# A change to a kernel

A Trainium2 kernel in raw Bass. Each change is traced through the code before it is run; then its result is given, and at the end why.

## The inputs

From the reference program:

~~~python
kernel_name = 'mk_adaln_d2_jaxref_r8_9b3cc8'
~~~

The reference program's inputs, by name, type and shape:

~~~text
L0_attn_x: float32 [4, 1024, 128]
L0_attn_Wq: float32 [128, 128]
L0_attn_Wk: float32 [128, 128]
L0_attn_Wv: float32 [256, 128]
L0_attn_Wg: float32 [256, 128]
L0_attn_Wo: float32 [128, 256]
L0_attn_gnorm_w: float32 [64]
L0_ffn_Wm: float32 [128, 128]
L0_ffn_bm: float32 [128]
L0_ffn_expert_emb: float32 [16, 16]
L0_ffn_W1: float32 [16, 16, 64]
L0_ffn_b1: float32 [16, 64]
L0_ffn_W2: float32 [16, 64, 16]
L0_ffn_b2: float32 [16, 16]
L0_ffn_Wo: float32 [128, 128]
L0_ffn_bo: float32 [128]
L0_c: float32 [4, 128]
L0_wmod: float32 [128, 768]
L1_attn_Q: float32 [64, 128, 16]
L1_attn_K: float32 [64, 128, 16]
L1_attn_V: float32 [64, 128, 16]
L1_attn_W: float32 [128, 64, 16]
L1_ffn_w_gate: float32 [352, 128]
L1_ffn_w_up: float32 [352, 128]
L1_ffn_w_down: float32 [128, 352]
L1_c: float32 [4, 128]
L1_wmod: float32 [128, 768]
~~~

## The kernel

This version passes the check below. Parts that the changes do not touch are left out, as marked.

~~~python
from contextlib import ExitStack
import concourse.bass as bass
from concourse import mybir
F32 = mybir.dt.float32
BF16 = mybir.dt.bfloat16
U32 = mybir.dt.uint32
ALU = mybir.AluOpType
ACT = mybir.ActivationFunctionType
AX_X = mybir.AxisListType.X
ds = bass.ds
B, T, D = 4, 1024, 128
P = 128
TB = T // P
NT = B * TB
GT = 4
GW = GT * P
NG = TB // GT
EPS = 1e-5
RH, RK, RV = 4, 32, 64
RVW = RH * RV
GH, HD, NE, NI = 8, 16, 16, 64
EP = NE // 2
HW = NE * HD // 2
X_PART = (0, 0, 1, 1, 0, 2)
W_PART = (0, 1, 0, 1, 2, 0)
KX = len(X_PART) * HD
KST = KX + 3
AH, AD = 16, 64
AP = AH // 2
FI = 352
FC = (128, 128, 96)
QB = 16
ROUND = 0.5 * 1.5 * 2.0 ** 23
BELOW_HALF = 1.0 - 2.0 ** -23
BIG = 1e30
ONE = 1
def columns(*items):
    at, where = 0, {}
    for name, width in items:
        where[name] = (at, width)
        at += width
    return where, at
CONSTS, CW = columns(("ident", P), ("chunk_decay", 1), ("gnorm", 1), ("causal", P), ("rank", NE), ("pick", 2 * 32),
                     ("b2", 2), ("bm", 1))
R_CONSTS, RCW = columns(("cos", T), ("sin", T), ("decay_mask", RH * P), ("q_decay", P), ("k_decay", P),
                        ("head_block", RVW))
def freed(base, k, ring):
    return base + max(k - ring + 1, 0)
def block_model_kernel(nc, io, out, stop=4):
    ctx = ExitStack()
    with ctx:
        def sem(name):
            return ctx.enter_context(nc.semaphore(name))
        def sems(prefix, names):
            return {n: sem(prefix + n) for n in names.split()}
        def sb(name, shape, dt=F32):
            return ctx.enter_context(nc.sbuf_tensor(name, shape, dt))
        banks = ctx.enter_context(nc.psum_tensor("banks", [P, 8, 512], F32))
# ... lines 59 to 71 left out
        ARENA = 43500
        arena = sb("arena", [P, ARENA])
        class Carver:
            def __init__(self, at=0):
                self.at = at
# ... lines 77 to 90 left out
        def cst(name):
            at, width = CONSTS[name]
            return const[:, at:at + width]
# ... lines 94 to 98 left out
        hT = carve(NG, GW)
        PHASE = carve.at
# ... lines 101 to 105 left out
        OVER = carve.at
# ... lines 107 to 152 left out
        FW = GT * FI
# ... lines 154 to 191 left out
        delta = carve(2, D)
        assert carve.at <= W1_AT, carve.at
        def rcst(name):
            at, width = R_CONSTS[name]
            return r_const[:, at:at + width]
        parts_dram = nc.dram_tensor("parts_dram", (2 * B, P, 3, GW), BF16).ap()
        wT_dram = nc.dram_tensor("wT_dram", (2 * B, P, GW), F32).ap()
# ... lines 199 to 205 left out
        rstd_ready = sem("rstd_ready")
# ... lines 207 to 219 left out
            def __init__(self, eng, chain_sem):
                self.eng, self.sem, self.base, self.k = eng, chain_sem, 0, 0
            def at(self, base):
                self.base, self.k = base, 0
            def link(self, ins):
                ins.then_inc(self.sem, 1)
                self.k += 1
                self.eng.wait_ge(self.sem, self.base + self.k)
        def bank(n):
            return banks[:, n, :]
        def apart(eng):
            eng.sem_inc(kept_apart, 1)
        def rstd_of_batch(pool, phase, b):
            n = phase * B + b
            cols = ds(b * TB, TB)
            pool.wait_ge(stats_ready, n + 1)
            apart(pool)
            pool.tensor_tensor(rstd[:, cols], meanvar[:, cols, 1], eps[:, :], ALU.add).then_inc(var_ready, 1)
            pool.wait_ge(var_ready, n + 1)
            apart(pool)
            pool.tensor_tensor(rstd[:, cols], rstd[:, cols], minus_half[:, :], ALU.pow).then_inc(rstd_ready, 1)
        def norm_group(dve, phase, sg, b, g):
            if g == 0:
                dve.wait_ge(rstd_ready, phase * B + b + 1)
            dve.wait_ge(sg["xnT"], ONE + freed(NG * b, g, NG))
            for k in range(GT):
                tile = b * TB + g * GT + k
                dve.tensor_scalar(xn[:, g, k, :], x[:, ds(tile, 1), :], meanvar[:, ds(tile, 1), 0],
                                  rstd[:, ds(tile, 1)], ALU.subtract, ALU.mult).then_inc(sg["xn"], 1)
        def transpose_group(pe, sg, b, g, to):
            for k in range(GT):
                pe.wait_ge(sg["xn"], ONE + TB * b + GT * g + k + 1)
                last = pe.transpose(bank(to)[:, k * P:(k + 1) * P], xn[:, g, k, :], ident)
            last.then_inc(sg["xnT"], 1)
        def modulate_group(act, sg, b, g, layer, shift, scale, frm):
            act.wait_ge(sg["xnT"], ONE + NG * b + g + 1)
            apart(act)
            act.activation(hT[:, g, :], bank(frm), ACT.Identity, scale=mod_cols[:, layer, scale, ds(b, 1)],
                           bias=mod_cols[:, layer, shift, ds(b, 1)]).then_inc(sg["hT"], 1)
        def keep_stats(dve, sg, b):
            dve.wait_ge(sg["mv"], ONE + TB * b + TB)
            apart(dve)
            dve.tensor_copy(meanvar[:, ds(TB * b, TB), :], tile_meanvar[:, :, :]).then_inc(stats_ready, 1)
        def update_tile(dve, sg, n, tile, gated, t):
            dve.wait_ge(sg["delta"], ONE + n + 1)
            dve.tensor_tensor(x[:, ds(tile, 1), :], x[:, ds(tile, 1), :], gated, ALU.add).then_inc(sg["x"], 1)
            dve.wait_ge(sg["x"], ONE + n + 1)
            apart(dve)
            dve.bn_stats(tile_stats[:, t, :], x[:, ds(tile, 1), :]).then_inc(sg["bn"], 1)
            dve.wait_ge(sg["bn"], ONE + n + 1)
            apart(dve)
            dve.bn_aggr(tile_meanvar[:, t, :], tile_stats[:, t, :]).then_inc(sg["mv"], 1)
        ROUTE_STEPS = 14
        def split(dve, to, rest, frm, done, base):
            chain = Chain(dve, done)
            chain.at(ONE + base)
            chain.link(dve.tensor_copy(to[:, 0, :], frm))
            chain.link(dve.tensor_tensor(rest, frm, to[:, 0, :], ALU.subtract))
            chain.link(dve.tensor_copy(to[:, 1, :], rest))
            chain.link(dve.tensor_tensor(to[:, 2, :], rest, to[:, 1, :], ALU.subtract))
        def route_group(dve, chain, b, g):
            def by(a):
                return a.rearrange("p (n e) -> p n e", e=NE)
            n = GT * GH
            R = {k: by(v[:, g, :]) for k, v in route.items()}
            m = {k: v[:, g, :] for k, v in small.items()}
            W = {k: v.unsqueeze(2).broadcast_to([P, n, NE]) for k, v in m.items()}
# ... lines 287 to 289 left out
            chain.link(dve.tensor_reduce(m["max1"], logits, AX_X, ALU.max))
            dve.wait_ge(e["exp"], ONE + NG * b)
            dve.tensor_tensor(R["l0"], logits, W["max1"], ALU.subtract).then_inc(e["l0"], 1)
            dve.wait_ge(e["l0"], ONE + NG * b + g + 1)
# ... lines 294 to 302 left out
            chain.link(dve.tensor_tensor(R["one2"], R["one1"], R["one2"], ALU.add))
            dve.wait_ge(e["exp"], ONE + NG * b + g + 1)
            chain.link(dve.tensor_reduce(m["sum"], R["e"], AX_X, ALU.add))
            chain.link(dve.reciprocal(m["inv"], m["sum"]))
            chain.link(dve.tensor_tensor(R["one2"], R["one2"], R["e"], ALU.mult))
            dve.tensor_tensor(R["w"], R["one2"], W["inv"], ALU.mult).then_inc(e["w"], 1)
        QUANT_STEPS = 9
        def quantise(dve, chain, to, frm, width):
            def by(v):
                return v.rearrange("p (n q) -> p n q", q=QB)
            def small(v):
                return v[:, 0:width // QB]
            def wide(v):
                return v[:, 0:width // QB].unsqueeze(2).broadcast_to([P, width // QB, QB])
# ... lines 317 to 325 left out
            chain.link(dve.tensor_tensor(by(to), by(xs), wide(q_scale), ALU.mult))
        def update_group(dve, sg, frm, n, b, g, layer, row, last=False):
            group = ds(TB * b + GT * g, GT)
            gates = mod_rows[:, ds(layer * B + b, 1), row, :].broadcast_to([P, GT, D])
            dve.tensor_tensor(delta_g[:, :, :], frm.rearrange("p (k d) -> p k d", k=GT), gates, ALU.mult).then_inc(sg["delta"], 1)
            dve.wait_ge(sg["delta"], ONE + n + 1)
            dve.tensor_tensor(x[:, group, :], x[:, group, :], delta_g[:, :, :], ALU.add).then_inc(sg["x"], 1)
            dve.wait_ge(sg["x"], ONE + n + 1)
            apart(dve)
            if last:
                return
            for k in range(GT):
                dve.bn_stats(tile_stats[:, GT * g + k, :], x[:, ds(TB * b + GT * g + k, 1), :]).then_inc(sg["bn"], 1)
            dve.wait_ge(sg["bn"], ONE + GT * n + GT)
            apart(dve)
            for k in range(GT):
                dve.bn_aggr(tile_meanvar[:, GT * g + k, :], tile_stats[:, GT * g + k, :]).then_inc(sg["mv"], 1)
            if g == NG - 1:
                keep_stats(dve, sg, b)
        PIECES_BEFORE = [sum(2 * (1 + k // GT) for k in range(i)) for i in range(TB + 1)]
        PIECES = PIECES_BEFORE[TB]
        def take_turned(eng, n, i, hh, prev):
            done = a[("even", "odd")[hh]]
            for half in range(1 + i // GT):
                w = min(GW, (i + 1) * P - half * GW)
                eng.wait_ge(a["pT"], ONE + PIECES * n + PIECES_BEFORE[i] + 2 * half + hh + 1)
                if half == 0:
                    eng.wait_ge(a["pv"], ONE + TB * n + i - 1 + (i == 0 and not prev))
                to = probsT[:, 2 * (i % 2) + hh, half * GW:half * GW + w]
                if hh == 0:
                    eng.tensor_copy(to, bank(4)[:, 0:w]).then_inc(done, 1)
                else:
                    eng.activation(to, bank(5)[:, 0:w], ACT.Copy).then_inc(done, 1)
        PROJECTIONS = (("q", 0), ("k", 0), ("q", 1), ("k", 1), ("v", 0), ("v", 1))
        TAKEN_BY_SCALAR = (0, 2, 4)
        AHEAD = ((TB - 2, 0), (TB - 2, 1), (TB - 2, 2), (TB - 1, 0), (TB - 1, 2))
        def take_projection(eng, n, parity, m, frm):
            name, g = PROJECTIONS[m]
            eng.wait_ge(a["proj"], ONE + len(PROJECTIONS) * n + m + 1)
            to = {"q": q_pair[:, parity, g * GW:(g + 1) * GW], "k": k_pair[:, parity, g * GW:(g + 1) * GW],
                  "v": v_pair[:, parity, g * GT:(g + 1) * GT, :].rearrange("p t v -> p (t v)")}[name]
            if m in TAKEN_BY_SCALAR:
                eng.activation(to, bank(frm), ACT.Copy, scale=1.0 / (2 * AD) if name == "q" else 1.0).then_inc(a[name + "_sb"], 1)
            else:
                eng.tensor_copy(to, bank(frm)).then_inc(a[name + "_sb"], 1)
        def pairs_of_batch(eng, b, pair):
            pair(AP * b, 0, 0, False, 0)
            with eng.Fori(0, AP // 2 - 1) as i:
                pair(AP * b + 2 * i + 1, 2 * i + 1, 1, True, i + 1)
                pair(AP * b + 2 * i + 2, 2 * i + 2, 0, True, i + 1)
            pair(AP * b + AP - 1, AP - 1, 1, True, None)
        @block.sync
        def _(sp):
# ... lines 379 to 415 left out
                def widen(c2, c):
                    by_expert = wT_dram[ds(c, 1)].rearrange("o (n e) t -> e (o n) t", e=NE // 2)
                    for x8 in range(NE // 2):
                        sp.dma_start(w_wide[x8 * HD:(x8 + 1) * HD, c2, :, :],
                                     by_expert[x8:x8 + 1].broadcast_to([HD, 2 * GH, GW])).then_inc(e[f"wide{c2}"], 16)
# ... lines 421 to 429 left out
            if stop >= 3:
                sp.wait_ge(e["x"], ONE + NG * B)
                sp.dma_start(w_z, io["wz"]).then_inc(a["wz"], 16)
                def load_pair(p, parity):
                    sp.dma_start(w_qkv[:, parity, :, :], io["qkv"][ds(p, 1)].rearrange("o c n d -> (o c) n d")).then_inc(a[f"w{parity}"], 16)
# ... lines 435 to 443 left out
                with sp.Fori(0, B) as b:
                    with sp.Fori(0, AP // 2 - 1) as i:
                        for parity in range(2):
                            sp.wait_ge(a["proj"], ONE + len(PROJECTIONS) * (AP * b + 2 * i + parity + 1))
                            load_pair(2 * i + parity + 2, parity)
                    for parity in range(2):
                        sp.wait_ge(a["proj"], ONE + len(PROJECTIONS) * (AP * b + AP - 2 + parity + 1))
                        load_pair(parity, parity)
                for parity in range(2):
                    sp.wait_ge(a[f"w{parity}"], ONE + 16 * (AP // 2 * B + 1))
                sp.sem_inc(f["free"], 1)
            if stop >= 4:
# ... lines 456 to 473 left out
        def _(pool):
# ... lines 475 to 506 left out
                    if 2 <= step:
                        t, s = step - 2, step % 2
                        pool.wait_ge(r["norm"], ONE + TB * b + t + 1)
                        pool.wait_ge(r["gatedT"], ONE + freed(TB * b, t, 2))
                        pool.tensor_tensor(o_gated[:, s, :], o_norm[:, s, :], gate[:, t, :], ALU.mult).then_inc(r["gated"], 1)
            if stop >= 2:
                pool.wait_ge(r["x"], ONE + NT)
                pool.memset(stack[KX:KX + 3, :, :, :], 1.0).then_inc(e["ones"], 1)
                pool.wait_ge(e["ones"], ONE + 1)
                pool.memset(ones[0:1, :], 1.0).then_inc(e["ones"], 1)
                pool.wait_ge(e["ones"], ONE + 2)
                with pool.Fori(0, B) as b:
                    rstd_of_batch(pool, 1, b)
            if stop >= 3:
                with pool.Fori(0, B) as b:
                    rstd_of_batch(pool, 2, b)
                pool.wait_ge(e["x"], ONE + NG * B)
                pool.memset(w_raw, 0.0).then_inc(f["zero"], 1)
            if stop >= 4:
# ... lines 526 to 528 left out
        def _(act):
# ... lines 530 to 574 left out
            if stop >= 2:
                with act.Fori(0, B) as b:
# ... lines 577 to 584 left out
                    for g in range(NG):
                        act.wait_ge(e["l0"], ONE + NG * b + g + 1)
                        act.activation(route["e"][:, g, :], route["l0"][:, g, :], ACT.Exp).then_inc(e["exp"], 1)
                    for g in range(NG):
                        act.wait_ge(e["wT"], ONE + NG * b + g + 1)
                        act.wait_ge(e[f"wT_out{g}"], ONE + 16 * b)
                        act.activation(wT[:, g, :], bank(5 + g), ACT.Copy).then_inc(e["wT_sbuf"], 1)
                act.wait_ge(e["w"], ONE + NG * B)
                act.activation(gelu_first[:, :], minus_half[:, 0:1], ACT.Gelu).then_inc(e["first"], 1)
                with act.Fori(0, NG * B) as c:
                    with act.Fori(0, GH) as j:
# ... lines 596 to 598 left out
                            act.activation(hidden[:, u, :], banks[:, 2 * (u % 2):2 * (u % 2) + 2, :].rearrange("p n t -> p (n t)"),
                                           ACT.Gelu).then_inc(e["gelu"], 1)
                    act.wait_ge(e["comb"], ONE + c + 1)
                    act.wait_ge(e["out"], ONE + c)
                    act.activation(combT, bank(6), ACT.Copy).then_inc(e["combT"], 1)
            if stop >= 3:
                with act.Fori(0, B) as b:
                    for g in range(NG):
                        modulate_group(act, a, b, g, 1, 0, 1, g)
                    def take_y(n, p, half):
                        act.wait_ge(a["pv"], ONE + TB * n + GT * half + GT)
                        apart(act)
                        act.activation(yT[:, ds(p, 1), half * GW:(half + 1) * GW].rearrange("p o t -> p (o t)"), bank(6 + half),
                                       ACT.Copy).then_inc(a["y"], 1)
                    def pair(n, p, parity, prev, next_turn):
                        for step in range(TB):
                            for hh in range(2):
                                u = 2 * step + hh
                                w = (step + 1) * P
                                act.wait_ge(a["max"], ONE + 2 * TB * n + u + 1)
                                turned = PIECES_BEFORE[step - 1] if step else (PIECES_BEFORE[TB - 1] - PIECES if prev else 0)
                                act.wait_ge(a["pT"], ONE + PIECES * n + turned)
                                act.activation(probs[:, 2 * (step % 2) + hh, 0:w], banks[:, 2 * hh:2 * hh + 2, :].rearrange("p n t -> p (n t)")[:, 0:w],
                                               ACT.Exp, bias=neg_max[:, u:u + 1], accum_out=denom[:, u:u + 1]).then_inc(a["exp"], 1)
                            if next_turn is not None and step == TB - 2:
                                take_projection(act, n + 1, 1 - parity, 0, 6)
                            if step:
                                take_turned(act, n, step - 1, 1, prev)
                            elif prev:
                                take_turned(act, n - 1, TB - 1, 1, True)
                            if prev and step == 1:
                                take_y(n - 1, p - 1, 1)
                            if step == GT + 1:
                                take_y(n, p, 0)
                            if next_turn is not None and step >= TB - 2:
                                take_projection(act, n + 1, 1 - parity, 2 * (step - TB + 3), 6)
                        if next_turn is None:
                            take_turned(act, n, TB - 1, 1, True)
                            take_y(n, p, 1)
                    act.wait_ge(a["z"], ONE + 2 * b)
                    for m in TAKEN_BY_SCALAR:
                        take_projection(act, AP * b, 0, m, 2 + m)
                    pairs_of_batch(act, b, pair)
            if stop >= 4:
                for n, (to, width) in enumerate(((gateT, 3 * P), (upT, 3 * P))):
                    act.wait_ge(f["wT"], ONE + n + 1)
                    act.activation(to, bank(n)[:, 0:width], ACT.Copy).then_inc(f["wT_sb"], 1)
                act.wait_ge(f["wT"], ONE + 3)
                act.activation(downT[:, 0:2, :], bank(2)[:, 0:2 * P].rearrange("p (c n) -> p c n", c=2), ACT.Copy).then_inc(f["wT_sb"], 1)
                act.activation(downT[0:FC[2], 2, :], bank(2)[0:FC[2], 2 * P:3 * P], ACT.Copy).then_inc(f["wT_sb"], 1)
                def take_rows(b, g):
                    act.wait_ge(f["rows_qT"], ONE + NG * b + g + 1)
                    act.wait_ge(f["up"], ONE + TB * b)
                    act.activation(rows_qT[:, g, :], bank(0), ACT.Copy).then_inc(f["x_sb"], 1)
                def gate_tanh(b, g, tiles):
                    for k in tiles:
                        act.wait_ge(f["up"], ONE + TB * b + GT * g + k + 1)
                        act.wait_ge(f["gated"], ONE + freed(TB * b, GT * g + k, 2))
                        act.activation(f_tanh[:, k % 2, :], bank(1 + 2 * (k % 2))[:, 0:FI], ACT.Tanh, scale=0.5).then_inc(f["tanh"], 1)
                def take_hidden(b, g):
                    for k in range(GT):
                        act.wait_ge(f["hT"], ONE + TB * b + GT * g + k + 1)
                        act.wait_ge(f["out"], ONE + freed(TB * b, GT * g + k, 2))
                        act.activation(f_quantT[:, k % 2, 0:2, :], bank(5 + k % 2)[:, 0:2 * P].rearrange("p (c n) -> p c n", c=2), ACT.Copy).then_inc(f["h_sb"], 1)
                        act.activation(f_quantT[0:FC[2], k % 2, 2, :], bank(5 + k % 2)[0:FC[2], 2 * P:3 * P], ACT.Copy).then_inc(f["h_sb"], 1)
# ... lines 664 to 679 left out
        def _(pe):
# ... lines 681 to 696 left out
            with pe.Fori(0, B) as b:
                for g in range(NG):
                    pe.wait_ge(r["hT"], ONE + NG * b + g)
                    if g == 0:
                        pe.wait_ge(r["delta"], ONE + TB * b)
                        pe.wait_ge(r["dstate_read"], ONE + TB * b)
                        pe.wait_ge(r["norm"], ONE + TB * b)
                    transpose_group(pe, r, b, g, 0)
                    pe.wait_ge(r["hT"], ONE + NG * b + g + 1)
                    for m in range(8):
                        pe.wait_ge(r["proj_read"], ONE + freed(16 * b, 8 * g + m, 2))
# ... lines 708 to 757 left out
            if stop >= 2:
                pe.wait_ge(loaded["experts"], 16 * 7)
                pe.wait_ge(r["delta"], ONE + NT)
                with pe.Fori(0, B) as b:
                    for g in range(NG):
                        pe.wait_ge(e["hT"], ONE + NG * b + g)
                        transpose_group(pe, e, b, g, 0)
                        pe.wait_ge(e["hT"], ONE + NG * b + g + 1)
                        pe.wait_ge(e["t"], ONE + freed(NG * b, g, 2))
                        pe.matmul(bank(1 + g), wm, hT[:, g, :], start=True, stop=True).then_inc(e["wm"], 1)
                    for g in range(NG):
                        pe.wait_ge(e["t"], ONE + NG * b + g + 1)
# ... lines 770 to 781 left out
                pe.wait_ge(e["wT_sbuf"], ONE + NG * B)
                pe.wait_ge(e["spread"], ONE + 16 * len(X_PART) * NG * B)
                pe.sem_inc(e["gelu"], 2)
                pe.sem_inc(e["mm2"], 2)
# ... lines 786 to 789 left out
                def hidden_unit(cj, u):
                    pe.wait_ge(e["gelu"], ONE + 4 * cj + u + 1)
                    for n in range(2):
                        pair = 2 * u + n
                        last = pe.matmul(bank(2 * (u % 2) + n), w1_stack[0:KST, pair * P:(pair + 1) * P],
                                         stack_flat[0:KST, ds(cj, 1), :].rearrange("k o t -> k (o t)"), start=True, stop=True)
                    last.then_inc(e["hid"], 1)
                def outputs(cj, half):
                    pe.wait_ge(e["gelu"], ONE + 2 + 4 * cj + 2 * half + 2)
                    pe.wait_ge(e["z"], ONE + 2 * cj + half + 1)
                    for n in range(4):
                        last = pe.matmul(bank(4 + half)[32 * n:32 * n + 32, :], w2_pairs[:, 4 * half + n, :],
                                         hidden[:, 2 * half + n // 2, n % 2 * GW:(n % 2 + 1) * GW], start=True, stop=True)
                    last.then_inc(e["mm2"], 1)
                def head_group(cj, last=False):
                    for half in range(2):
                        if not (last and half):
                            for u in range(2):
                                hidden_unit(cj + half, (2 * (1 - half)) + u)
                        outputs(cj, half)
                stack_flat = stack.rearrange("p c j t -> p (c j) t")
                def combine(c, c2):
# ... lines 812 to 819 left out
                    pe.wait_ge(e["combT"], ONE + c + 1)
                    pe.wait_ge(e["delta"], ONE + c)
                    for k in range(GT):
                        to = bank(7)[:, k * P:(k + 1) * P]
# ... lines 824 to 827 left out
                for u in range(2):
                    hidden_unit(0, u)
                def chunk(c, c2, last=False):
                    with pe.Fori(0, GH - last) as j:
                        head_group(GH * c + j)
                    if last:
                        head_group(GH * c + GH - 1, last=True)
                    combine(c, c2)
                with pe.Fori(0, B - 1) as b:
                    chunk(2 * b, 0)
                    chunk(2 * b + 1, 1)
                chunk(2 * B - 2, 0)
                chunk(2 * B - 1, 1, last=True)
            if stop >= 3:
                pe.wait_ge(e["delta"], ONE + NG * B)
                pe.wait_ge(mask16, 2)
                with pe.Fori(0, B) as b:
                    for g in range(NG):
                        pe.wait_ge(a["delta"], ONE + NG * b)
                        transpose_group(pe, a, b, g, g)
                    def project(n, turn, parity, m, to):
                        name, g = PROJECTIONS[m]
                        if m == 0:
                            pe.wait_ge(a[f"w{parity}"], ONE + 16 * turn + 16)
                        which = "qkv".index(name)
                        if name != "v":
                            last = pe.matmul(bank(to), w_qkv[:, parity, which, :], hT[:, g, :], start=True, stop=True)
                        else:
                            for k in range(GT):
                                last = pe.matmul(bank(to)[:, k * P:(k + 1) * P], hT[:, g, k * P:(k + 1) * P], w_qkv[:, parity, which, :],
                                                 start=True, stop=True)
                        last.then_inc(a["proj"], 1)
                    def project_next(n, turn, parity, m):
                        if m == 0:
                            pe.wait_ge(a["y"], ONE + 2 * (n - 1) + 1)
                        else:
                            name, g = PROJECTIONS[m - 1]
                            pe.wait_ge(a[name + "_sb"], ONE + 2 * n + g + 1)
                        project(n, turn, parity, m, 6)
                    def scores_of(n, parity, i, prev):
                        if i % GT == 0:
                            pe.wait_ge(a["q_sb"], ONE + 2 * n + i // GT + 1)
                            pe.wait_ge(a["k_sb"], ONE + 2 * n + i // GT + 1)
                        for hh in range(2):
                            head = slice(hh * AD, (hh + 1) * AD)
                            if i or prev:
                                pe.wait_ge(a["exp"], ONE + 2 * TB * n + 2 * (i - 1) + hh + 1)
                            for at in range(0, (i + 1) * P, GW):
                                w = min(GW, (i + 1) * P - at)
                                pe.matmul(bank(2 * hh + at // GW)[:, 0:w], q_pair[head, parity, i * P:(i + 1) * P], k_pair[head, parity, at:at + w],
                                          start=True, stop=False, skip_group_check=True)
                            diag = i * P % GW
                            pe.matmul(bank(2 * hh + i // GT)[:, diag:diag + P], ident16[:, :], causal16[:, :], start=False, stop=True,
                                      skip_group_check=True).then_inc(a["s"], 1)
                    def values_of(n, parity, i, part=None):
                        key_tiles = {None: range(i + 1), 0: range((i + 1) // 2), 1: range((i + 1) // 2, i + 1)}[part]
                        if i == 0:
                            pe.wait_ge(a["v_sb"], ONE + 2 * n + 2)
                        if i == GT and part != 1:
                            pe.wait_ge(a["y"], ONE + 2 * n)
                        if part != 1:
                            pe.wait_ge(a["even"], ONE + PIECES // 2 * n + PIECES_BEFORE[i + 1] // 2)
                            pe.wait_ge(a["odd"], ONE + PIECES // 2 * n + PIECES_BEFORE[i + 1] // 2)
                        for kk in key_tiles:
                            for hh in range(2):
                                last = pe.matmul(bank(6 + i // GT)[hh * AD:(hh + 1) * AD, i % GT * P:(i % GT + 1) * P],
                                                 v_pair[:, parity, kk, hh * AD:(hh + 1) * AD], probsT[:, 2 * (i % 2) + hh, kk * P:(kk + 1) * P],
                                                 start=(kk == 0), stop=(kk == i), skip_group_check=True)
                        if part != 0:
                            last.then_inc(a["pv"], 1)
                    def turn_probs(n, i, half):
                        for hh in range(2):
                            if half == 0:
                                pe.wait_ge(a["norm"], ONE + 2 * TB * n + 2 * i + hh + 1)
                            pe.wait_ge(a[("even", "odd")[hh]], ONE + PIECES // 2 * n + PIECES_BEFORE[i] // 2 + half)
                            for kk in range(GT * half, min(GT * half + GT, i + 1)):
                                last = pe.transpose(bank(4 + hh)[:, kk % GT * P:(kk % GT + 1) * P],
                                                    probs[:, 2 * (i % 2) + hh, kk * P:(kk + 1) * P], ident)
                            last.then_inc(a["pT"], 1)
                    def pair(n, p, parity, prev, next_turn):
                        for step in range(TB):
                            def next_piece(slot):
                                if next_turn is not None and (step, slot) in AHEAD:
                                    project_next(n + 1, AP // 2 * b + next_turn, 1 - parity, AHEAD.index((step, slot)))
                            scores_of(n, parity, step, prev)
                            next_piece(0)
                            two = (step - 1) % TB >= GT
                            if step == 1 and prev:
                                values_of(n - 1, 1 - parity, TB - 1)
                            elif step >= 2 or prev:
                                values_of(*((n, parity, step - 2) if step else (n - 1, 1 - parity, TB - 2)), 0 if two else None)
                            if two and (step or prev):
                                turn_probs(*((n, step - 1) if step else (n - 1, TB - 1)), 0)
                                next_piece(1)
                                values_of(*((n, parity, step - 2) if step else (n - 1, 1 - parity, TB - 2)), 1)
                                turn_probs(*((n, step - 1) if step else (n - 1, TB - 1)), 1)
                            elif step:
                                if step == 1 and not prev:
                                    pe.wait_ge(a["q_sb"], ONE + 2 * n + 2)
                                    pe.wait_ge(a["k_sb"], ONE + 2 * n + 2)
                                turn_probs(n, step - 1, 0)
                            if prev and step == 0:
                                project_next(n, 0, parity, 5)
                            next_piece(2)
                        if next_turn is None:
                            for part in range(2):
                                values_of(n, parity, TB - 2, part)
                                turn_probs(n, TB - 1, part)
                            values_of(n, parity, TB - 1)
                    pe.wait_ge(a["hT"], ONE + NG * b + NG)
                    for m in range(len(PROJECTIONS)):
                        project(AP * b, AP // 2 * b, 0, m, 2 + m)
                    pairs_of_batch(pe, b, pair)
                    pe.wait_ge(a["wz"], ONE + 16)
                    pe.wait_ge(a["y"], ONE + 2 * AP * b + 2 * AP)
                    pe.wait_ge(a["exp"], ONE + 2 * TB * AP * b + 2 * TB * AP)
                    for t in range(TB):
                        for p in range(AP):
                            last = pe.matmul(bank(t // GT)[:, t % GT * P:(t % GT + 1) * P], yT[:, p, t * P:(t + 1) * P], w_z[:, p, :],
                                             start=(p == 0), stop=(p == AP - 1))
                        if t % GT == GT - 1:
                            last.then_inc(a["z"], 1)
            if stop >= 4:
                pe.wait_ge(a["delta"], ONE + NG * B)
                pe.wait_ge(f["wq"], ONE + 1)
                for n in range(2):
                    for c in range(3):
                        last = pe.transpose(bank(n)[:, c * P:(c + 1) * P], w_quant[:, (3 * n + c) * P:(3 * n + c + 1) * P], ident)
                    last.then_inc(f["wT"], 1)
# ... lines 957 to 960 left out
                def turn_rows(b, g):
                    n = NG * b + g
                    pe.wait_ge(f["rows_q"], ONE + n + 1)
                    pe.wait_ge(f["x_sb"], ONE + n)
                    for k in range(GT):
                        last = pe.transpose(bank(0)[:, k * P:(k + 1) * P], rows_q[:, g, k * P:(k + 1) * P], ident)
                    last.then_inc(f["rows_qT"], 1)
                def gate_and_up(b, g, tiles):
                    for k in tiles:
                        pe.wait_ge(f["x_sb"], ONE + NG * b + g + 1)
                        pe.wait_ge(f["hidden"], ONE + freed(TB * b, GT * g + k, 2))
                        lhs = rows_qT[:, g, k * P:(k + 1) * P]
                        pe.matmul(bank(1 + 2 * (k % 2))[:, 0:FI], lhs, gateT[:, 0:FI], start=True, stop=True)
                        pe.matmul(bank(2 + 2 * (k % 2))[:, 0:FI], lhs, upT[:, 0:FI], start=True, stop=True).then_inc(f["up"], 1)
                def down(b, g):
                    n = NG * b + g
                    pe.wait_ge(f["hidden_q"], ONE + n + 1)
                    for k in range(GT + 1):
                        if k < GT:
                            pe.wait_ge(f["h_sb"], ONE + 2 * freed(TB * b, GT * g + k, 2))
                            for c in range(3):
                                last = pe.transpose(bank(5 + k % 2)[0:FC[c], c * P:(c + 1) * P],
                                                    f_quant[:, g, k * FI + c * P:k * FI + c * P + FC[c]], ident)
                            last.then_inc(f["hT"], 1)
                        if k >= 1:
                            if k == 1:
                                pe.wait_ge(f["delta"], ONE + n)
                            pe.wait_ge(f["h_sb"], ONE + 2 * (TB * b + GT * g + k - 1) + 2)
                            for c in range(3):
# ... lines 990 to 1008 left out
        def _(dve):
            dve.wait_ge(setup["tanh"], 1)
            dve.scalar_tensor_tensor(out=c_twice, in0=c_tanh, scalar=1.0, in1=cT, op0=ALU.add, op1=ALU.mult).then_inc(setup["twice"], 1)
            dve.wait_ge(setup["twice"], 1)
            dve.tensor_scalar(c_silu, c_twice, 0.5, None, ALU.mult).then_inc(setup["silu"], 1)
            dve.wait_ge(setup["silu"], 1)
            dve.tensor_copy(c_wide, c_silu.unsqueeze(2).broadcast_to([P, 2 * B, P])).then_inc(setup["wide"], 1)
# ... lines 1016 to 1025 left out
            for k in (1, 4):
                dve.tensor_scalar(mod_cols[:, :, k, :], mod_cols[:, :, k, :], 1.0, None, ALU.add).then_inc(setup["cols"], 1)
            dve.tensor_scalar(mod_rows[:, B:2 * B, 2, :], mod_rows[:, B:2 * B, 2, :], 1.0, None, ALU.add).then_inc(setup["rows"], 1)
            for n, k in enumerate((0, 3)):
                g = mod_rows[:, :, k, :]
# ... lines 1031 to 1045 left out
            with dve.Fori(0, B) as b:
# ... lines 1047 to 1063 left out
                for step in range(TB + 4):
# ... lines 1065 to 1092 left out
                    if 4 <= step:
                        t = step - 4
                        n = TB * b + t
                        dve.wait_ge(r["out"], ONE + n + 1)
                        dve.tensor_tensor(delta[:, t % 2, :], bank(0)[:, 0:D], mod_rows[:, ds(b, 1), 0, :].rearrange("p o d -> p (o d)"), ALU.mult).then_inc(r["delta"], 1)
                        update_tile(dve, r, n, n, delta[:, t % 2, :], t)
                keep_stats(dve, r, b)
# ... lines 1100 to 1124 left out
                                                         op0=ALU.add, op1=ALU.mult).then_inc(e["z"], 1)
                        dve.wait_ge(e["out"], ONE + c + 1)
                        update_group(dve, e, bank(7), c, b, c2, 0, 3)
            if stop >= 3:
                dve.tensor_copy(ident16[:, :], ident).then_inc(mask16, 1)
                dve.tensor_copy(causal16[:, :], cst("causal")).then_inc(mask16, 1)
                with dve.Fori(0, B) as b:
                    for g in range(NG):
                        norm_group(dve, 2, a, b, g)
                    def pair(n, p, parity, prev, next_turn):
                        for step in range(TB):
                            for hh in range(2):
                                u = 2 * step + hh
                                dve.wait_ge(a["s"], ONE + 2 * TB * n + u + 1)
                                dve.tensor_reduce(neg_max[:, u:u + 1], banks[:, 2 * hh:2 * hh + 2, :].rearrange("p n t -> p (n t)")[:, 0:(step + 1) * P],
                                                  AX_X, ALU.max, negate=True).then_inc(a["max"], 1)
                            if next_turn is not None and step >= TB - 2:
                                take_projection(dve, n + 1, 1 - parity, 2 * (step - TB + 2) + 1, 6)
                            if step:
                                take_turned(dve, n, step - 1, 0, prev)
                            elif prev:
                                take_turned(dve, n - 1, TB - 1, 0, True)
                                take_projection(dve, n, parity, 5, 6)
                            for hh in range(2):
                                u = 2 * step + hh
                                dve.wait_ge(a["exp"], ONE + 2 * TB * n + u + 1)
                                dve.reciprocal(inv_den[:, u:u + 1], denom[:, u:u + 1]).then_inc(a["inv"], 1)
                                row = probs[:, 2 * (step % 2) + hh, 0:(step + 1) * P]
                                dve.wait_ge(a["inv"], ONE + 2 * TB * n + u + 1)
                                dve.tensor_scalar(row, row, inv_den[:, u:u + 1], None, ALU.mult).then_inc(a["norm"], 1)
                        if next_turn is None:
                            take_turned(dve, n, TB - 1, 0, True)
                    for m in range(len(PROJECTIONS)):
                        if m not in TAKEN_BY_SCALAR:
                            take_projection(dve, AP * b, 0, m, 2 + m)
                    pairs_of_batch(dve, b, pair)
                    for g in range(NG):
                        dve.wait_ge(a["z"], ONE + NG * b + g + 1)
                        update_group(dve, a, bank(g), NG * b + g, b, g, 1, 0)
            if stop >= 4:
                chain = Chain(dve, f_step)
                dve.wait_ge(f["w"], ONE + 16 * 5)
                quantise(dve, chain, w_quant, w_raw, 6 * P + FI)
                dve.sem_inc(f["wq"], 1)
                dve.wait_ge(f["free"], ONE + 1)
                W_STEPS, R_STEPS, G_STEPS = QUANT_STEPS, QUANT_STEPS + 2, 2 * QUANT_STEPS + 2
                def quantise_rows(b, g):
                    dve.wait_ge(rstd_ready, 3 * B + b + 1)
                    for k in range(GT):
                        tile = TB * b + GT * g + k
# ... lines 1175 to 1184 left out
                def gated_rows(b, g):
                    for k in range(GT):
                        m = TB * b + GT * g + k
                        dve.wait_ge(f["tanh"], ONE + m + 1)
                        dve.wait_ge(f["hidden"], ONE + freed(TB * b, GT * g + k, 2))
                        dve.scalar_tensor_tensor(out=f_gated[:, k % 2, :], in0=f_tanh[:, k % 2, :], scalar=1.0,
                                                 in1=bank(1 + 2 * (k % 2))[:, 0:FI], op0=ALU.add, op1=ALU.mult).then_inc(f["gated"], 1)
                        dve.wait_ge(f["gated"], ONE + m + 1)
                        dve.scalar_tensor_tensor(out=f_hidden[:, g, k * FI:(k + 1) * FI], in0=f_gated[:, k % 2, :], scalar=0.5,
                                                 in1=bank(2 + 2 * (k % 2))[:, 0:FI], op0=ALU.mult, op1=ALU.mult).then_inc(f["hidden"], 1)
                def quantise_hidden(b, g):
                    dve.wait_ge(f["hidden"], ONE + TB * b + GT * g + GT)
                    dve.wait_ge(f["hT"], ONE + TB * b)
                    quantise(dve, chain, f_quant[:, g, :], f_hidden[:, g, :], FW)
                    dve.sem_inc(f["hidden_q"], 1)
                def update(b, g):
                    dve.wait_ge(f["out"], ONE + TB * b + GT * g + GT)
                    update_group(dve, f, bank(7), NG * b + g, b, g, 1, 3, last=True)
# ... lines 1203 to 1218 left out
def kernel(**inputs):
# ... lines 1220 to 1222 left out
    def f(name):
        return np.asarray(inputs[name])
    const, r_const = np.zeros((P, CW), np.float32), np.zeros((P, RCW), np.float32)
    def put(name, a):
        to, (at, width) = (const, CONSTS[name]) if name in CONSTS else (r_const, R_CONSTS[name])
        to[:a.shape[0], at:at + width] = a
# ... lines 1229 to 1232 left out
    put("cos", np.tile(cos, (2 * RH, 1)))
    put("sin", np.tile(np.concatenate([-sin, sin]), (RH, 1)))
# ... lines 1235 to 1245 left out
    put("rank", np.tile(NE - np.arange(NE), (P, 1)))
# ... lines 1247 to 1252 left out
    def swapped(w):
        return w.reshape(RH, 2, RK // 2, D)[:, ::-1].reshape(RH * RK, D)
# ... lines 1255 to 1288 left out
    for name in arrays:
        a = np.ascontiguousarray(arrays[name])
        arrays[name] = a
        io[name] = nc.dram_tensor(f"in_{name}", a.shape, mybir.dt.from_np(a.dtype), kind="ExternalInput").ap()
    out = nc.dram_tensor("out_0", (B, T, D), F32, kind="ExternalOutput").ap()
# ... lines 1294 to 1297 left out
~~~

## The check

Each version is built for the chip and then run in the instruction-level simulator with its race detector on. The run must end, and the outputs must be finite and agree with the reference within bounds. A version can fail by a data race, a semaphore race, a deadlock, NaN or inf, wrong values, a read of memory that it has not written, or a refusal by the build. The simulator fills memory that was never written with NaN and refuses most reads of bytes that still belong to an earlier tile.

## Change 1, to the kernel above

~~~diff
--- before.py
+++ after.py
@@ -368,6 +368,12 @@
                 eng.activation(to, bank(frm), ACT.Copy, scale=1.0 / (2 * AD) if name == "q" else 1.0).then_inc(a[name + "_sb"], 1)
             else:
                 eng.tensor_copy(to, bank(frm)).then_inc(a[name + "_sb"], 1)
+        NORM_BANKS = (6, 0)
+        def batches(eng, attention_batch):
+            attention_batch(0, True, 1)
+            with eng.Fori(1, B - 1) as b:
+                attention_batch(b, False, b + 1)
+            attention_batch(B - 1, False, None)
         def pairs_of_batch(eng, b, pair):
             pair(AP * b, 0, 0, False, 0)
             with eng.Fori(0, AP // 2 - 1) as i:
@@ -510,13 +516,14 @@
                         pool.wait_ge(r["gatedT"], ONE + freed(TB * b, t, 2))
                         pool.tensor_tensor(o_gated[:, s, :], o_norm[:, s, :], gate[:, t, :], ALU.mult).then_inc(r["gated"], 1)
             if stop >= 2:
+                with pool.Fori(0, B) as b:
+                    rstd_of_batch(pool, 1, b)
+                pool.wait_ge(rstd_ready, 2 * B)
                 pool.wait_ge(r["x"], ONE + NT)
                 pool.memset(stack[KX:KX + 3, :, :, :], 1.0).then_inc(e["ones"], 1)
                 pool.wait_ge(e["ones"], ONE + 1)
                 pool.memset(ones[0:1, :], 1.0).then_inc(e["ones"], 1)
                 pool.wait_ge(e["ones"], ONE + 2)
-                with pool.Fori(0, B) as b:
-                    rstd_of_batch(pool, 1, b)
             if stop >= 3:
                 with pool.Fori(0, B) as b:
                     rstd_of_batch(pool, 2, b)
@@ -602,9 +609,7 @@
                     act.wait_ge(e["out"], ONE + c)
                     act.activation(combT, bank(6), ACT.Copy).then_inc(e["combT"], 1)
             if stop >= 3:
-                with act.Fori(0, B) as b:
-                    for g in range(NG):
-                        modulate_group(act, a, b, g, 1, 0, 1, g)
+                def attention_batch(b, first, next_b):
                     def take_y(n, p, half):
                         act.wait_ge(a["pv"], ONE + TB * n + GT * half + GT)
                         apart(act)
@@ -634,11 +639,23 @@
                                 take_projection(act, n + 1, 1 - parity, 2 * (step - TB + 3), 6)
                         if next_turn is None:
                             take_turned(act, n, TB - 1, 1, True)
+                            if next_b is not None:
+                                modulate(next_b)
                             take_y(n, p, 1)
+                            if next_b is not None:
+                                first_pair(next_b)
+                    def modulate(b):
+                        for g in range(NG):
+                            modulate_group(act, a, b, g, 1, 0, 1, NORM_BANKS[g])
+                    def first_pair(b):
+                        for m in TAKEN_BY_SCALAR:
+                            take_projection(act, AP * b, 0, m, 2 + m)
+                    if first:
+                        modulate(b)
+                        first_pair(b)
                     act.wait_ge(a["z"], ONE + 2 * b)
-                    for m in TAKEN_BY_SCALAR:
-                        take_projection(act, AP * b, 0, m, 2 + m)
                     pairs_of_batch(act, b, pair)
+                batches(act, attention_batch)
             if stop >= 4:
                 for n, (to, width) in enumerate(((gateT, 3 * P), (upT, 3 * P))):
                     act.wait_ge(f["wT"], ONE + n + 1)
@@ -841,10 +858,7 @@
             if stop >= 3:
                 pe.wait_ge(e["delta"], ONE + NG * B)
                 pe.wait_ge(mask16, 2)
-                with pe.Fori(0, B) as b:
-                    for g in range(NG):
-                        pe.wait_ge(a["delta"], ONE + NG * b)
-                        transpose_group(pe, a, b, g, g)
+                def attention_batch(b, first, next_b):
                     def project(n, turn, parity, m, to):
                         name, g = PROJECTIONS[m]
                         if m == 0:
@@ -865,18 +879,21 @@
                             pe.wait_ge(a[name + "_sb"], ONE + 2 * n + g + 1)
                         project(n, turn, parity, m, 6)
                     def scores_of(n, parity, i, prev):
+                        if i == 0 and not prev:
+                            pe.wait_ge(a["delta"], ONE + NG * b)
                         if i % GT == 0:
                             pe.wait_ge(a["q_sb"], ONE + 2 * n + i // GT + 1)
                             pe.wait_ge(a["k_sb"], ONE + 2 * n + i // GT + 1)
-                        for hh in range(2):
-                            head = slice(hh * AD, (hh + 1) * AD)
-                            if i or prev:
-                                pe.wait_ge(a["exp"], ONE + 2 * TB * n + 2 * (i - 1) + hh + 1)
-                            for at in range(0, (i + 1) * P, GW):
-                                w = min(GW, (i + 1) * P - at)
+                        for at in range(0, (i + 1) * P, GW):
+                            w = min(GW, (i + 1) * P - at)
+                            for hh in range(2):
+                                head = slice(hh * AD, (hh + 1) * AD)
+                                if at == 0 and (i or prev):
+                                    pe.wait_ge(a["exp"], ONE + 2 * TB * n + 2 * (i - 1) + hh + 1)
                                 pe.matmul(bank(2 * hh + at // GW)[:, 0:w], q_pair[head, parity, i * P:(i + 1) * P], k_pair[head, parity, at:at + w],
                                           start=True, stop=False, skip_group_check=True)
-                            diag = i * P % GW
+                        diag = i * P % GW
+                        for hh in range(2):
                             pe.matmul(bank(2 * hh + i // GT)[:, diag:diag + P], ident16[:, :], causal16[:, :], start=False, stop=True,
                                       skip_group_check=True).then_inc(a["s"], 1)
                     def values_of(n, parity, i, part=None):
@@ -933,10 +950,25 @@
                             for part in range(2):
                                 values_of(n, parity, TB - 2, part)
                                 turn_probs(n, TB - 1, part)
+                            if next_b is not None:
+                                pe.wait_ge(a["y"], ONE + 2 * n + 1)
+                                pe.wait_ge(a["exp"], ONE + 2 * TB * n + 2 * TB)
+                                for g in range(NG):
+                                    transpose_group(pe, a, next_b, g, NORM_BANKS[g])
                             values_of(n, parity, TB - 1)
-                    pe.wait_ge(a["hT"], ONE + NG * b + NG)
-                    for m in range(len(PROJECTIONS)):
-                        project(AP * b, AP // 2 * b, 0, m, 2 + m)
+                            if next_b is not None:
+                                pe.wait_ge(a["even"], ONE + PIECES // 2 * n + PIECES // 2)
+                                pe.wait_ge(a["odd"], ONE + PIECES // 2 * n + PIECES // 2)
+                                pe.wait_ge(a["y"], ONE + 2 * n + 2)
+                                first_pair(next_b)
+                    def first_pair(b):
+                        pe.wait_ge(a["hT"], ONE + NG * b + NG)
+                        for m in range(len(PROJECTIONS)):
+                            project(AP * b, AP // 2 * b, 0, m, 2 + m)
+                    if first:
+                        for g in range(NG):
+                            transpose_group(pe, a, b, g, NORM_BANKS[g])
+                        first_pair(b)
                     pairs_of_batch(pe, b, pair)
                     pe.wait_ge(a["wz"], ONE + 16)
                     pe.wait_ge(a["y"], ONE + 2 * AP * b + 2 * AP)
@@ -947,6 +979,7 @@
                                              start=(p == 0), stop=(p == AP - 1))
                         if t % GT == GT - 1:
                             last.then_inc(a["z"], 1)
+                batches(pe, attention_batch)
             if stop >= 4:
                 pe.wait_ge(a["delta"], ONE + NG * B)
                 pe.wait_ge(f["wq"], ONE + 1)
@@ -1128,9 +1161,7 @@
             if stop >= 3:
                 dve.tensor_copy(ident16[:, :], ident).then_inc(mask16, 1)
                 dve.tensor_copy(causal16[:, :], cst("causal")).then_inc(mask16, 1)
-                with dve.Fori(0, B) as b:
-                    for g in range(NG):
-                        norm_group(dve, 2, a, b, g)
+                def attention_batch(b, first, next_b):
                     def pair(n, p, parity, prev, next_turn):
                         for step in range(TB):
                             for hh in range(2):
@@ -1152,15 +1183,25 @@
                                 row = probs[:, 2 * (step % 2) + hh, 0:(step + 1) * P]
                                 dve.wait_ge(a["inv"], ONE + 2 * TB * n + u + 1)
                                 dve.tensor_scalar(row, row, inv_den[:, u:u + 1], None, ALU.mult).then_inc(a["norm"], 1)
+                            if next_turn is None and next_b is not None and step in (GT - 1, GT):
+                                norm_group(dve, 2, a, next_b, step - GT + 1)
                         if next_turn is None:
                             take_turned(dve, n, TB - 1, 0, True)
-                    for m in range(len(PROJECTIONS)):
-                        if m not in TAKEN_BY_SCALAR:
-                            take_projection(dve, AP * b, 0, m, 2 + m)
+                            if next_b is not None:
+                                first_pair(next_b)
+                    def first_pair(b):
+                        for m in range(len(PROJECTIONS)):
+                            if m not in TAKEN_BY_SCALAR:
+                                take_projection(dve, AP * b, 0, m, 2 + m)
+                    if first:
+                        for g in range(NG):
+                            norm_group(dve, 2, a, b, g)
+                        first_pair(b)
                     pairs_of_batch(dve, b, pair)
                     for g in range(NG):
                         dve.wait_ge(a["z"], ONE + NG * b + g + 1)
                         update_group(dve, a, bank(g), NG * b + g, b, g, 1, 0)
+                batches(dve, attention_batch)
             if stop >= 4:
                 chain = Chain(dve, f_step)
                 dve.wait_ge(f["w"], ONE + 16 * 5)
~~~

### Trace

1. The hunks, in diff order.
   - `NORM_BANKS = (6, 0)`, and `batches`, which peels batch 0 and batch 3 around `Fori(1, B - 1)`.
   - Pool: phase-1 `rstd_of_batch` moves ahead of the `stack`/`ones` memsets, and a wait `rstd_ready >= 2*B` is added.
   - ACT: `modulate` and `first_pair` for the next batch move into the last pair; hT and banks 6, 0, 2, 4, 6.
   - PE: the same for the transposes and first projections; a new `a["delta"]` wait in `scores_of`; score matmuls reordered.
   - DVE: `norm_group` of the next batch at steps 3 and 4 of the last pair; first projections before the `a["z"]` waits.

2. Names and loop values. `modulate` and `first_pair` are defined below `pair`, but `pair` runs only from `pairs_of_batch`, after those definitions. `Fori(1, 3)` gives b = 1, 2, so the batches are 0, 1, 2, 3 with next_b 1, 2, 3, None. `b` in `project_next(n + 1, AP // 2 * b + next_turn, ...)` is now the parameter. The expression `b + 1` feeds `ds(b, 1)` and products; the kernel already computes `chunk(2 * b + 1, 1)` and then `GH * c + j`. Nothing is unbound.

3. Pool. Could the earlier rstd overwrite values still read? Phase 1, batch b, has n = 4 + b and waits `stats_ready >= 5 + b`. That increment is the copy in `keep_stats`, behind `mv` of all eight tiles, which come from x updates that needed the normalised rows of batch b. So phase-0 reads of those columns are over. The last phase-1 count is 8, which is `2 * B`. The retention work on DVE does not need `e["ones"]` in any printed line, and the memsets keep the `r["x"]` wait. Phase 2 still waits `stats_ready >= 9 + b`. No cycle is formed.

4. DVE norm for next_b = 1 in pair n = 7. At step 3, g = 0: `rstd_ready >= 10` comes from pool phase 2; `xnT >= ONE + freed(2, 0, 2)` = ONE + 2, batch 0's two transposes. At step 4, g = 1: freed(2, 1, 2) = 2, the same. Each tile increments `a["xn"]` from ONE+8 to ONE+16, in DVE order. x, meanvar and rstd columns 8 to 15 belong to batch 1, while the later `update_group` and `keep_stats` of batch 0 touch tiles 0 to 7. Where `xn` lies relative to the attention buffers is in left-out carving lines; the printed text shows no overlap.

5. PE banks for the early transposes, n = 7. Bank 6 held value tiles 0 to 3; `a["y"] >= ONE + 15` is `take_y(7, 7, 0)` on ACT at step 5. Bank 0 held scores; `a["exp"] >= ONE + 128` is the last exponential of pair 7, itself behind `a["max"]`, so DVE's reads are over too. Does the following `values_of(n, parity, 7)` touch either bank? It uses bank 6 + 7//4 = 7. It does not, so ACT may read 6 and 0 during it.

6. Could hT be overwritten while projections read it? The last reader for pair 7 is `project_next(n, 0, parity, 5)` at step 0. ACT writes hT only after `xnT` from transposes issued later on PE, and the Trainium skill's TensorE page states that MATMULs complete in program order. Closed.

7. Deadlock at the hand-over. PE issues `turn_probs(7, 7, 0/1)`, then waits y and exp, both reached by ACT before `take_turned(7, 7)`. The transposes need xn, made at DVE steps 3 and 4. ACT then does `take_turned`, `modulate`, `take_y(..., 1)`. PE's `values_of(7)` needs even and odd, produced before modulate; `take_y` needs pv ONE+64 from it. Then PE waits y ONE+16 and hT ONE+4, both ahead of ACT's `first_pair`. DVE finishes `take_turned`, then waits for proj. The chain moves forward only.

8. First projections of batch 1, banks 2 to 7. Banks 2 and 3: exp complete. Banks 4 and 5: even/odd at ONE + PIECES//2*8. Bank 6: hT wait covers modulate's read. Bank 7: y ONE+16. Weights: turn 4 needs `w0 >= ONE + 80`; with one initial load, three in the inner loop and one after it, five loads arrive, the last after proj of pair 6, so it does not depend on batch 1. The initial load is in left-out lines, but this count is unchanged. Destinations use parity 0; pair 7 uses parity 1, and pair 6's parity-0 values ended on PE at step 1 of pair 7.

9. The z matmuls then write banks 0 and 1. Bank 0's modulate read is behind the hT wait in `first_pair`; bank 1 is behind exp. `yT` overwriting by batch 1 is still behind ACT's `a["z"] >= ONE + 2*b` before `pairs_of_batch`. ACT's projections moved ahead of that wait touch no yT.

10. First scores of batch 1, n = 8. Banks 0 and 2 at i = 0: `a["delta"] >= ONE + 2` shows that DVE has read z from banks 0 and 1; `q_sb >= ONE + 17` frees bank 2. Bank 3 at i = 4 is behind `k_sb`, bank 1 behind delta. Banks 4 and 5 wait on q_sb and k_sb ONE+18 at step 1; banks 6 and 7 on v_sb ONE+18. DVE reaches delta after `first_pair` and z, neither of which needs these scores.

11. `v_sb` is incremented by ACT (m = 4) and DVE (m = 5). Could one stand for the other? For the first pair the wait is 2n+2, both increments. The wait 2n+1 in `project_next` concerns a later n whose m = 5 has not yet been issued. Closed.

12. Score order at i = 4: bank 0, bank 2, bank 1, bank 3, then causal into 1 and 3. Each head's exp wait precedes its first bank. The two 64-row tiles write different banks, so the skill's warning about different row tiles in one PSUM bank is avoided. Each bank gets its own start before the accumulating causal matmul. `a["s"]` still counts head 0 then head 1.

13. End cases. Batch 0: transposes to 6 and 0 follow `e["delta"] >= ONE + 8`; ACT's `combT` and gelu reads are waited for in PE's own combine and outputs. Batch 3: next_b is None, so nothing is prefetched.

14. Forecast: every moved access has a wait in front of it. The riskiest is the early transpose into bank 0, closed by `pe.wait_ge(a["exp"], ONE + 2 * TB * n + 2 * TB)`, with bank 6 closed by the y wait. The residue is the unseen placement of `xn`. A pass is expected.

Verdict before the run: it passes the check (chance of passing: 83 in 100).

### Result

The version passed the check.

## Why change 1 passed

A near version failed with a data race:

~~~text
RaceCondition: Serialization hazard (Pool instruction with Q7 core 6 writing SBUF partitions 96-111 then Pool instruction with Q7 core 0 writing SBUF partitions 96-111): the earlier instruction is Pool instruction #148 and engine Pool is only synchronized with Pool instructions through #147 when the current instruction issues; two Q7 cores both reading, or both writing, the same 16 SBUF partitions at the same time can corrupt data and hang the Pool engine (seen on trn2 hardware). Make the Pool engine wait for the earlier instruction's completion before it issues the current one.
Earlier instruction:
[cut]
~~~

From that version to this one:

~~~diff
--- before.py
+++ after.py
@@ -519,4 +519,5 @@
                 with pool.Fori(0, B) as b:
                     rstd_of_batch(pool, 1, b)
+                pool.wait_ge(rstd_ready, 2 * B)
                 pool.wait_ge(r["x"], ONE + NT)
                 pool.memset(stack[KX:KX + 3, :, :, :], 1.0).then_inc(e["ones"], 1)
~~~

The easiest place to break was Pool. The change moves `rstd_of_batch(pool, 1, b)` ahead of the `stack` memset, so the last `ALU.pow`, which increments `rstd_ready`, becomes the Pool instruction just before it.

That `pow` is not waited on inside `rstd_of_batch`. Nor does `r["x"] >= ONE + NT` order it: that count comes from the x updates, which precede the statistics the `pow` depends on.

The `pow` operand starts at partition 0, so core 6 writes partitions 96-111. The memset starts at `KX` = 6 * 16 = 96, so core 0 writes there. Different bytes do not help.

The near version lacks only `pool.wait_ge(rstd_ready, 2 * B)`. Its message names core 6 then core 0 on 96-111, with Pool synchronised only through #147. Instruction #148 is likely the last `pow`, #147 the add before it, covered by `var_ready`; the instruction listing is cut.

Phases 0 and 1 give 4 + 4 = 8 increments, so the wait for 8 requires that last `pow`. The rule comes from the message; the cores' lack of ordering is also stated by the Trainium skill's GPSIMD page.

In the earlier kernel the memsets came first, likely behind the gating multiplies through `r["x"]`, and `e["ones"] >= ONE + 2` separated them from the `pow`.

On a chip. No chip run of this version is shown, and a pass in the simulator leaves that open.

The trace in hindsight. The forecast was right. Step 3 decided the point: it recounts the added wait as 8 = `2 * B`, which is correct, but it treats Pool only as a question of overwritten values and cycles. It does not ask what the new wait protects, namely the change of start partition from 0 to 96 between neighbouring Pool instructions. Step 14 names bank 0 as the riskiest access, while the near version broke on Pool.

The PE, ACT and DVE recounts hold: y at ONE+15 and ONE+16, exp at ONE+128, `w0` at ONE+80, pv at ONE+64. Steps 4 and 8 left the placement of `xn` and the initial weight load to left-out lines; the pass settles both for the simulator.

To carry over. When a change makes two Pool instructions with different start partitions neighbours, check which Q7 core serves each 16-partition window and whether Pool waits for the earlier instruction's completion, even if the bytes are disjoint.
